# A change to a kernel

A Trainium2 kernel in Tile for eight cores. Each change is traced through the code before it is run; then its result is given, and at the end why.

## The inputs

From the reference program:

~~~python
kernel_name = 'mk_xattn_ffn_d1_seqx_r4_cf50e4'
~~~

The reference program's inputs, by name, type and shape, before any split over the cores:

~~~text
x: bfloat16 [2, 1024, 256]
ctx_1024: bfloat16 [2, 77, 256]
mask_1xSxS2_ff0: bfloat16 [1, 1024, 77]
L0_xattn_kernel_q: bfloat16 [256, 256]
L0_xattn_bias_q: bfloat16 [256]
L0_xattn_kernel_k: bfloat16 [256, 256]
L0_xattn_bias_k: bfloat16 [256]
L0_xattn_kernel_v: bfloat16 [256, 256]
L0_xattn_bias_v: bfloat16 [256]
L0_ffn_gate_w: bfloat16 [256, 32]
L0_ffn_shared_gate_w: bfloat16 [256, 512]
L0_ffn_shared_up_w: bfloat16 [256, 512]
L0_ffn_shared_down_w: bfloat16 [512, 256]
L0_ffn_routed_gate_w: bfloat16 [32, 256, 512]
L0_ffn_routed_up_w: bfloat16 [32, 256, 512]
L0_ffn_routed_down_w: bfloat16 [32, 512, 256]
~~~

## The kernel

This version passes the check below.

~~~python
import concourse.bass as bass
import concourse.tile as tile
from concourse import mybir
BF = mybir.dt.bfloat16
F16 = mybir.dt.float16
F32 = mybir.dt.float32
MD = mybir.dt.float32r
I32 = mybir.dt.int32
U32 = mybir.dt.uint32
ALU = mybir.AluOpType
ACT = mybir.ActivationFunctionType
AX = mybir.AxisListType
DRAM = bass.MemoryType.DRAM
PSUM = bass.MemoryType.PSUM
EIGHT = ("core_a", "core_b", "hbm")
FOUR = ("core_b", "hbm")
GROUP = [list(range(8))]
NOV = 2
NR = 4 + NOV
M128 = 1.5 * 2.0 ** 30
NKEY = 77
NK = 78
def input_shard_spec():
    return {
        "x": ("core_a", FOUR, None),
        "ctx_1024": ("core_a", None, None),
        "mask_1xSxS2_ff0": (None, FOUR, None),
        "L0_ffn_routed_gate_w": (EIGHT, None, None),
        "L0_ffn_routed_up_w": (EIGHT, None, None),
        "L0_ffn_routed_down_w": (EIGHT, None, None),
    }
def kernel(tc, ins, outs):
    nc = tc.nc
    V, S, G, PE, SP = nc.vector, nc.scalar, nc.gpsimd, nc.tensor, nc.sync
    out = outs[0]
    pidv = nc.vector.partition_id()
    with (
        tc.tile_pool(name="cst", bufs=1) as cst,
        tc.tile_pool(name="wk", bufs=1) as wk,
        tc.tile_pool(name="rot", bufs=2) as rot,
        tc.tile_pool(name="dram", bufs=1, space=DRAM) as dp,
        tc.tile_pool(name="ps", bufs=2, space=PSUM) as ps,
        tc.manual_schedule(),
    ):
        def load(eng, shape, src, name, pool=cst):
            t = pool.tile(shape, BF, name=name)
            eng.dma_start(out=t[:], in_=src)
            return t
        wq = load(SP, [128, 2, 256], ins["L0_xattn_kernel_q"][:].rearrange("(k p) d -> p k d", p=128), "wq")
        ctx = load(SP, [NKEY, 256], ins["ctx_1024"][0], "ctx")
        wkk = load(SP, [128, 2, 256], ins["L0_xattn_kernel_k"][:].rearrange("(k p) d -> p k d", p=128), "wkk")
        x = load(SP, [128, 2, 256], ins["x"][0].rearrange("(t p) f -> p t f", p=128), "x")
        wv = load(SP, [128, 2, 256], ins["L0_xattn_kernel_v"][:].rearrange("(k p) d -> p k d", p=128), "wv")
        bvr = load(SP, [1, 256], ins["L0_xattn_bias_v"][:].unsqueeze(0), "bvr")
        mask = load(SP, [128, 2, NKEY], ins["mask_1xSxS2_ff0"][0].rearrange("(t p) f -> p t f", p=128), "mask")
        gw = load(SP, [128, 2, 32], ins["L0_ffn_gate_w"][:].rearrange("(k p) e -> p k e", p=128), "gw")
        sg = load(SP, [128, 2, 512], ins["L0_ffn_shared_gate_w"][:].rearrange("(k p) i -> p k i", p=128), "sg")
        su = load(SP, [128, 2, 512], ins["L0_ffn_shared_up_w"][:].rearrange("(k p) i -> p k i", p=128), "su")
        sd = load(SP, [128, 4, 256], ins["L0_ffn_shared_down_w"][:].rearrange("(k p) i -> p k i", p=128), "sd")
        rg = cst.tile([128, 4, 2, 512], BF, name="rg")
        ru = cst.tile([128, 4, 2, 512], BF, name="ru")
        rd = cst.tile([128, 4, 4, 256], BF, name="rd")
        def routed_load(r, names="gud"):
            for n in names:
                dst, src, k = {"g": (rg, "L0_ffn_routed_gate_w", 2), "u": (ru, "L0_ffn_routed_up_w", 2),
                               "d": (rd, "L0_ffn_routed_down_w", 4)}[n]
                SP.dma_start(out=dst[:, r], in_=ins[src][r].rearrange("(k p) i -> p k i", p=128))
        routed_load(0)
        routed_load(1)
        tinyo = wk.tile([128, 2], F32, name="tinyo")
        tiny = wk.tile([128, 2], F32, name="tiny")
        V.memset(tiny[:], 0.0)
        S.activation(tinyo[:], tiny[:], ACT.Exp)
        onesb = cst.tile([128, 128], BF, name="onesb")
        V.memset(onesb[:], 1.0)
        V.tensor_copy(tiny[:, 0:1], onesb[:, bass.ds(pidv, 1)])
        ident = cst.tile([128, 128], BF, name="ident")
        G.affine_select(out=ident[:], in_=onesb[:], compare_op=ALU.is_equal, fill=0.0, base=0,
                        pattern=[[-1, 128]], channel_multiplier=1)
        bkc = load(G, [128, 2], ins["L0_xattn_bias_k"][:].rearrange("(k p) -> p k", p=128), "bkc")
        bq = load(G, [128, 2], ins["L0_xattn_bias_q"][:].rearrange("(k p) -> p k", p=128), "bq")
        bvc = load(G, [128, 2], ins["L0_xattn_bias_v"][:].rearrange("(k p) -> p k", p=128), "bvc")
        negc = cst.tile([128, 2], BF, name="negc")
        V.memset(negc[:], -1.0 / 256.0)
        mhalf = cst.tile([128, 2], F32, name="mhalf")
        V.memset(mhalf[:], -0.5)
        ctxT = wk.tile([128, 2, NK], BF, name="ctxT")
        V.memset(ctxT[:, :, NKEY:NK], 0.0)
        p = wk.tile([128, 2, NK], MD, name="p")
        V.memset(p[:].bitcast(F32)[:, :, NKEY:NK], 0.0)
        identf = cst.tile([128, 128], MD, name="identf")
        V.tensor_copy(identf[:], ident[:])
        ipi = cst.tile([128, 128], I32, name="ipi")
        G.iota(ipi[:], pattern=[[1, 128]], base=0, channel_multiplier=0)
        zerob = cst.tile([128, 128], BF, name="zerob")
        G.memset(zerob[:], 0.0)
        ntri = cst.tile([128, 128], BF, name="ntri")
        G.affine_select(out=ntri[:], in_=zerob[:], compare_op=ALU.is_gt, fill=-1.0, base=0,
                        pattern=[[1, 128]], channel_multiplier=-1)
        none = cst.tile([128, 128], BF, name="none")
        G.memset(none[:], -1.0)
        bkf = wk.tile([128, 2], F32, name="bkf")
        G.tensor_scalar(bkf[:], bkc[:], 1.0 / 16.0, None, op0=ALU.mult)
        tki = cst.tile([128, 16], I32, name="tki")
        G.iota(tki[:], pattern=[[128, 16]], base=0, channel_multiplier=1)
        m8 = cst.tile([128, 32, 8], F32, name="m8")
        iof = cst.tile([128, 32], F32, name="iof")
        tkf = cst.tile([128, 16], F32, name="tkf")
        iop = cst.tile([128, 128, 8], BF, name="iop")
        t1i = cst.tile([128, 8, 4], I32, name="t1i")
        t2i = cst.tile([128, 8, 4], I32, name="t2i")
        m4 = cst.tile([128, 8, 4], F32, name="m4")
        id4 = wk.tile([128, 4], F32, name="id4")
        xall = dp.tile([2048, 256], BF, name="xall")
        mall = wk.tile([128, 8, 36], F32, name="mall")
        sall = wk.tile([128, 8, 2], F32, name="sall")
        dall = dp.tile([NR * 1024, 256], BF, name="dall")
        fall = [wk.tile([128, 8, 256], BF, name=f"fall{t}") for t in range(2)]
        cc = tc.collective(replica_groups=GROUP, sems=5 + NR, shared_outs=[
            xall[:], mall[:], sall[:], dall[:], fall[0][:], fall[1][:]]).__enter__()
        sems = list(cc.sems)
        def bcast(dst, src, pattern, acquire):
            sem = sems.pop()
            inc = cc.remote_dma_broadcast_einops(dst, src, remote_sem=sem, repeat=pattern)
            cc.wait_inc(sem, inc, acquire=[acquire])
        def small(shape, dtype=F32, name="sm", tag="sm"):
            return ps.tile(shape, dtype, name=name, tag=tag)
        def fill(dst, n):
            for _ in range(n):
                PE.matmul(dst, lhsT=onesb[:, :dst.shape[0]], rhs=onesb[:, :dst.shape[-1]], start=True, stop=True)
        wps = small([128, 128], F32, "wps", tag="d")
        fill(wps[:], 17)
        wmp = small([128, 2], F32, "wmp", tag="g")
        for j in range(2):
            for k in range(2):
                PE.matmul(wmp[:, j:j + 1], lhsT=wq[:, k, j * 128:(j + 1) * 128], rhs=negc[:, 0:1],
                          start=k == 0, stop=k == 1)
        ctp = small([128, 2, 80], BF, "ctp")
        for k in range(2):
            PE.transpose(ctp[:, k, :NKEY], ctx[:, k * 128:(k + 1) * 128], ident[:NKEY, :NKEY])
        wqps = [small([128, 256], BF, "wqp", tag="ud"[j]) for j in range(2)]
        for j in range(2):
            for k in range(2):
                PE.transpose(wqps[j][:, k * 128:(k + 1) * 128], wq[:, k, j * 128:(j + 1) * 128], ident[:])
        wmn = wk.tile([128, 2], F32, name="wmn")
        wqT = wk.tile([128, 2, 256], MD, name="wqT")
        V.tensor_copy(wmn[:], wmp[:])
        S.copy(ctxT[:, :, :NKEY], ctp[:, :, :NKEY])
        S.activation(wqT[:, 0, :], wqps[0][:], ACT.Identity, bias=wmn[:, 0:1])
        V.tensor_scalar(wqT[:, 1, :], wqps[1][:], wmn[:, 1:2], None, op0=ALU.add)
        kpp = small([128, 2, NK], F32, "kpp", tag="g")
        for j in range(2):
            for k in range(2):
                PE.matmul(kpp[:, j, :], lhsT=wkk[:, k, j * 128:(j + 1) * 128], rhs=ctxT[:, k, :],
                          start=k == 0, stop=k == 1)
        xp = small([128, 2, 256], BF, "xp")
        Ap = small([128, 2, NK], F32, "Ap", tag="d")
        fill(Ap[:].rearrange("p a b -> p (a b)")[:, 0:128], 3)
        for k in range(2):
            for t in range(2):
                PE.transpose(xp[:, k, t * 128:(t + 1) * 128], x[:, t, k * 128:(k + 1) * 128], ident[:])
        st1 = wk.tile([128, 2, 6], F32, name="st1")
        mv1 = wk.tile([128, 2, 2], F32, name="mv1")
        xT = wk.tile([128, 2, 256], BF, name="xT")
        kpT = wk.tile([128, 2, NK], MD, name="kpT")
        S.activation(kpT[:, 0, :], kpp[:, 0, :], ACT.Identity, bias=bkf[:, 0:1], scale=1.0 / 16.0)
        V.tensor_scalar(kpT[:, 1, :], kpp[:, 1, :], 1.0 / 16.0, bkf[:, 1:2], op0=ALU.mult, op1=ALU.add)
        V.bn_stats(st1[:, 0, :], x[:, 0, :])
        V.bn_stats(st1[:, 1, :], x[:, 1, :])
        S.copy(xT[:], xp[:])
        for t in range(2):
            V.bn_aggr(mv1[:, t, :], st1[:, t, :])
        ve1 = wk.tile([128, 2], F32, name="ve1")
        V.tensor_scalar(ve1[:], mv1[:, :, 1], 1e-5, None, op0=ALU.add)
        bqb = wk.tile([128, 2, 128], MD, name="bqb")
        G.tensor_copy(bqb[:], bq[:].unsqueeze(2).to_broadcast([128, 2, 128]))
        bvf = wk.tile([128, 2], F32, name="bvf")
        G.tensor_copy(bvf[:], bvc[:])
        rstd1 = wk.tile([128, 2], F32, name="rstd1")
        G.tensor_tensor(rstd1[:], ve1[:], mhalf[:], op=ALU.pow)
        xc = wk.tile([128, 2, 256], F32, name="xc")
        for t in range(2):
            G.tensor_scalar(xc[:, t, :], x[:, t, :], mv1[:, t, 0:1], None, op0=ALU.subtract)
        G.tensor_scalar(iop[:], ipi[:].unsqueeze(2).to_broadcast([128, 128, 8]), -63.5, None, op0=ALU.add)
        G.memset(m8[:], 1.0)
        G.memset(m8[:, :, 0:1], 0.0)
        G.iota(t1i[:], pattern=[[128, 8], [1024, 4]], base=64, channel_multiplier=0)
        G.iota(t2i[:], pattern=[[128, 8], [0, 4]], base=3 * 1024 + 64, channel_multiplier=0)
        G.memset(m4[:], 1.0)
        G.memset(m4[:, :, 0:1], 0.0)
        for k in range(2):
            for j in range(2):
                PE.matmul(Ap[:, k, :], lhsT=wqT[:, j, k * 128:(k + 1) * 128], rhs=kpT[:, j, :],
                          start=j == 0, stop=j == 1)
        ccp = small([128, NK], F32, "ccp", tag="g")
        for j in range(2):
            PE.matmul(ccp[:], lhsT=bqb[:, j, :], rhs=kpT[:, j, :], start=j == 0, stop=j == 1)
        Ah = wk.tile([128, 2, NK], BF, name="Ah")
        Al = wk.tile([128, 2, NK], BF, name="Al")
        S.copy(Ah[:], Ap[:])
        V.tensor_tensor(Al[:], Ap[:], Ah[:], op=ALU.subtract)
        cm = wk.tile([128, 2, NKEY], F32, name="cm")
        V.tensor_tensor(cm[:], mask[:], ccp[:, :NKEY].unsqueeze(1).to_broadcast([128, 2, NKEY]), op=ALU.add)
        V.tensor_copy(iof[:], ipi[:, 0:32])
        V.tensor_copy(tkf[:], tki[:])
        V.tensor_copy(id4[:], iof[:, bass.ds(pidv * 4, 4)])
        vtp = small([128, 2, NK], F32, "vtp", tag="u")
        for j in range(2):
            for k in range(2):
                PE.matmul(vtp[:, j, :], lhsT=wv[:, k, j * 128:(j + 1) * 128], rhs=ctxT[:, k, :],
                          start=k == 0, stop=k == 1)
        vpT = wk.tile([128, 2, NK], MD, name="vpT")
        for j in range(2):
            S.activation(vpT[:, j, :], vtp[:, j, :], ACT.Identity, bias=bvf[:, j:j + 1])
        lgps = [small([128, NK], F32, "lgp") for t in range(2)]
        vpp = small([NK, 256], F32, "vpp", tag="g")
        fill(vpp[:, 0:128], 4)
        for t in range(2):
            for n, part in enumerate((Ah, Al)):
                for k in range(2):
                    PE.matmul(lgps[t][:], lhsT=xT[:, k, t * 128:(t + 1) * 128], rhs=part[:, k, :],
                              start=n == 0 and k == 0, stop=n == 1 and k == 1)
        gsp = small([128, 32], F32, "gsp", tag="d")
        for k in range(2):
            PE.matmul(gsp[:], lhsT=onesb[:], rhs=gw[:, k, :], start=k == 0, stop=k == 1)
        for k in range(2):
            PE.matmul(vpp[:], lhsT=ctxT[:, k, :], rhs=wv[:, k, :], start=k == 0, stop=False)
        PE.matmul(vpp[:], lhsT=onesb[:1, :NK], rhs=bvr[:], start=False, stop=True)
        psm = wk.tile([128, 2], F32, name="psm")
        lg = wk.tile([128, 2, NKEY], F32, name="lg")
        nmx = wk.tile([128, 2], F32, name="nmx")
        rsm = wk.tile([128, 2], F32, name="rsm")
        pT = wk.tile([NK, 2, 128], MD, name="pT")
        for t in range(2):
            V.scalar_tensor_tensor(lg[:, t, :], in0=lgps[t][:, :NKEY], scalar=rstd1[:, t:t + 1], in1=cm[:, t, :],
                                   op0=ALU.mult, op1=ALU.add)
            V.tensor_reduce(nmx[:, t:t + 1], lg[:, t, :], axis=AX.X, op=ALU.max, negate=True)
            S.activation(p[:, t, :NKEY], lg[:, t, :], ACT.Exp, bias=nmx[:, t:t + 1], scale=1.0,
                         accum_out=psm[:, t:t + 1])
        gc = wk.tile([128, 2, 32], MD, name="gc")
        gch = wk.tile([128, 2, 2, 32], BF, name="gch")
        for k in range(2):
            V.scalar_tensor_tensor(gc[:, k, :], in0=gsp[:], scalar=-1.0 / 256.0, in1=gw[:, k, :],
                                   op0=ALU.mult, op1=ALU.add)
        V.tensor_copy(gch[:, 0], gc[:].bitcast(F32))
        V.tensor_tensor(gch[:, 1], gc[:].bitcast(F32), gch[:, 0], op=ALU.subtract)
        vst = wk.tile([NK, 6], F32, name="vst")
        vmv = wk.tile([NK, 2], F32, name="vmv")
        vpx = wk.tile([NK, 258], MD, name="vpx")
        nvm = wk.tile([NK, 1], F32, name="nvm")
        ptps = [small([NK, 128], F32, "ptp", tag="du"[t]) for t in range(2)]
        fill(ptps[0][:], 8)
        PE.matmul(ptps[0][:], lhsT=p[:, 0, :], rhs=identf[:], start=True, stop=True)
        vgp = small([NK, 32], F32, "vgp", tag="g")
        for k in range(2):
            PE.matmul(vgp[:], lhsT=vpT[:, k, :], rhs=gc[:, k, :], start=k == 0, stop=k == 1)
        vgx = wk.tile([NK, 32], MD, name="vgx")
        S.copy(vgx[:], vgp[:])
        fill(ptps[1][:], 4)
        PE.matmul(ptps[1][:], lhsT=p[:, 1, :], rhs=identf[:], start=True, stop=True)
        xgp = small([128, 2, 32], F32, "xgp", tag="sm")
        for t in range(2):
            for n in range(2):
                for k in range(2):
                    PE.matmul(xgp[:, t, :], lhsT=xT[:, k, t * 128:(t + 1) * 128], rhs=gch[:, n, k, :],
                              start=n == 0 and k == 0, stop=n == 1 and k == 1)
        xg = wk.tile([128, 2, 32], F32, name="xg")
        S.copy(xg[:], xgp[:])
        rtps = [small([128, 32], F32, "rtp", tag=("u", "sm")[t]) for t in range(2)]
        rl = wk.tile([128, 2, 32], F32, name="rl")
        mx8 = wk.tile([128, 2, 8], F32, name="mx8")
        ix8 = wk.tile([128, 2, 8], U32, name="ix8")
        def router(t):
            V.scalar_tensor_tensor(rl[:, t, :], in0=rtps[t][:], scalar=rsm[:, t:t + 1], in1=xg[:, t, :],
                                   op0=ALU.mult, op1=ALU.add)
        V.reciprocal(rsm[:, 0:1], psm[:, 0:1])
        V.tensor_copy(pT[:, 0, :], ptps[0][:])
        V.bn_stats(vst[:], vpp[:])
        V.tensor_copy(pT[:, 1, :], ptps[1][:])
        V.reciprocal(rsm[:, 1:2], psm[:, 1:2])
        for t in range(2):
            fill(rtps[t][:], 8)
            PE.matmul(rtps[t][:], lhsT=pT[:, t, :], rhs=vgx[:], start=True, stop=True)
        V.bn_aggr(vmv[:], vst[:])
        router(0)
        V.tensor_scalar(nvm[:], vmv[:, 0:1], -1.0, None, op0=ALU.mult)
        S.activation(vpx[:, 0:256], vpp[:], ACT.Identity, bias=nvm[:, 0:1])
        V.max(mx8[:, 0, :], rl[:, 0, :])
        router(1)
        V.max_index(ix8[:, 0, :], mx8[:, 0, :], rl[:, 0, :])
        V.max(mx8[:, 1, :], rl[:, 1, :])
        V.tensor_copy(vpx[:, 256:258], vmv[:, 0:1].to_broadcast([NK, 2]))
        V.max_index(ix8[:, 1, :], mx8[:, 1, :], rl[:, 1, :])
        meta = wk.tile([128, 36], F32, name="meta")
        oh = wk.tile([128, 2, 32], BF, name="oh")
        V.tensor_copy(meta[:, 0:2], ix8[:, :, 0])
        V.tensor_tensor(oh[:], meta[:, 0:2].unsqueeze(2).to_broadcast([128, 2, 32]),
                        iof[:].unsqueeze(1).to_broadcast([128, 2, 32]), op=ALU.is_equal)
        ops_ = []
        fps3 = small([128, 128], F32, "fps3", tag="u")
        fill(fps3[:], 8)
        for t in range(2):
            op_ = small([128, 258], F32, "op_", tag="gd"[t])
            ops_.append(op_)
            PE.matmul(op_[:], lhsT=pT[:, t, :], rhs=vpx[:], start=True, stop=True)
        lrp = small([128, 3, 32], F32, "lrp", tag="u")
        PE.matmul(lrp[:, 0, :], lhsT=ntri[:], rhs=oh[:, 0, :], start=True, stop=False)
        PE.matmul(lrp[:, 0, :], lhsT=none[:], rhs=oh[:, 1, :], start=False, stop=True)
        PE.matmul(lrp[:, 1, :], lhsT=ntri[:], rhs=oh[:, 1, :], start=True, stop=True)
        PE.matmul(lrp[:, 2, :], lhsT=onesb[:], rhs=oh[:, 0, :], start=True, stop=False)
        PE.matmul(lrp[:, 2, :], lhsT=onesb[:], rhs=oh[:, 1, :], start=False, stop=True)
        fps = small([128, 128], F32, "fps")
        fill(fps[:], 68)
        x2 = wk.tile([128, 2, 256], F32, name="x2")
        x2b = wk.tile([128, 2, 256], BF, name="x2b")
        sq = wk.tile([128, 2, 256], BF, name="sq")
        vs2 = wk.tile([128, 2], F32, name="vs2")
        m2 = wk.tile([128, 2], F32, name="m2")
        def res2(t):
            V.scalar_tensor_tensor(x2[:, t, :], in0=ops_[t][:, 0:256], scalar=rsm[:, t:t + 1], in1=xc[:, t, :],
                                   op0=ALU.mult, op1=ALU.add)
            S.copy(x2b[:, t, :], x2[:, t, :])
        lrj = wk.tile([128, 2, 32], F32, name="lrj")
        V.scalar_tensor_tensor(lrj[:], in0=lrp[:, 0:2, :], scalar=-63.5, in1=oh[:], op0=ALU.add, op1=ALU.mult)
        V.tensor_reduce(meta[:, 2:4], lrj[:], axis=AX.X, op=ALU.add)
        S.copy(meta[:, 4:36], lrp[:, 2, :])
        bcast(mall[:], meta[:], "R p f -> S p R f", mall[:])
        for t in range(2):
            res2(t)
        bcast(xall[:].rearrange("(a p) f -> p a f", p=128), x2b[:], "R p a f -> S p (R a) f", xall[:])
        for t in range(2):
            S.activation(sq[:, t, :], x2[:, t, :], ACT.Square, accum_out=vs2[:, t:t + 1])
        ve2 = wk.tile([128, 2], F32, name="ve2")
        G.tensor_scalar(ve2[:], vs2[:], 1.0 / 256.0, 1e-5, op0=ALU.mult, op1=ALU.add)
        rstd2 = wk.tile([128, 2], F32, name="rstd2")
        G.tensor_tensor(rstd2[:], ve2[:], mhalf[:], op=ALU.pow)
        zz = wk.tile([128, 2], F32, name="zz")
        G.tensor_tensor(zz[:], mx8[:, :, 0], rstd2[:], op=ALU.mult)
        th = wk.tile([128, 2], F32, name="th")
        S.activation(th[:], zz[:], ACT.Tanh, scale=0.5)
        hb = [wk.tile([128, 256], BF, name="hb") for t in range(2)]
        S.activation(hb[0][:], x2[:, 0, :], ACT.Copy, scale=rstd2[:, 0:1])
        sc = wk.tile([128, 2], F32, name="sc")
        G.tensor_scalar(sc[:], th[:], 1.0, 0.5, op0=ALU.add, op1=ALU.mult)
        G.tensor_tensor(sc[:], sc[:], rstd2[:], op=ALU.mult)
        bcast(sall[:], sc[:], "R p f -> S p R f", sall[:])
        G.memset(rg[0:1, 2, 0, 0:1], 0.0)
        routed_load(2, "gu")
        S.activation(tinyo[:], hb[0][:, 0:2], ACT.Silu)
        cn4 = wk.tile([128, 4, 8], F32, name="cn4")
        oh4 = wk.tile([128, 8, 2, 4], F32, name="oh4")
        inc4 = wk.tile([128, 4, 8], F32, name="inc4")
        oh4f = oh4[:].rearrange("p c t e -> p (c t) e")
        w0 = wk.tile([128, 16, 4], F32, name="w0")
        r5 = wk.tile([128, 8, 2, 5], F32, name="r5")
        rk = wk.tile([128, 16], F32, name="rk")
        b128 = wk.tile([128, 16], F32, name="b128")
        pos = wk.tile([128, 16], BF, name="pos")
        PARTS = ((0, 6), (6, 12), (12, 16))
        A1 = [wk.tile([128, 128, b - a], BF, name=f"A1{a}") for a, b in PARTS]
        R0 = wk.tile([128, 16, 4], F16, name="R0")
        n4 = wk.tile([128, 4], F32, name="n4")
        v4 = wk.tile([128, 4], F32, name="v4")
        x4 = wk.tile([128, 4], F32, name="x4")
        c4 = wk.tile([128, 16, 4], F32, name="c4")
        co = wk.tile([128, 16], F32, name="co")
        M = wk.tile([128, 16, NR], F32, name="M")
        b4 = b128[:].unsqueeze(2).to_broadcast([128, 16, 4])
        V.tensor_copy(cn4[:], mall[:, :, bass.ds(pidv * 4 + 4, 4)].rearrange("p c e -> p e c"))
        G.tensor_copy(r5[:, :, :, 4], mall[:, :, 2:4])
        V.tensor_tensor(oh4[:], mall[:, :, 0:2].unsqueeze(3).to_broadcast([128, 8, 2, 4]),
                        id4[:].unsqueeze(1).unsqueeze(1).to_broadcast([128, 8, 2, 4]), op=ALU.is_equal)
        V.tensor_tensor_scan(inc4[:].rearrange("p e c -> p (e c)"), m8[:, 0:4, :].rearrange("p e c -> p (e c)"),
                             cn4[:].rearrange("p e c -> p (e c)"), 0.0, op0=ALU.mult, op1=ALU.add)
        V.tensor_tensor(w0[:], oh4f, tkf[:].unsqueeze(2).to_broadcast([128, 16, 4]), op=ALU.mult)
        V.tensor_tensor(r5[:, :, :, 0:4], inc4[:].rearrange("p e c -> p c e").unsqueeze(2).to_broadcast([128, 8, 2, 4]),
                        oh4[:], op=ALU.mult)
        V.tensor_scalar(n4[:], inc4[:, :, 7], -64.5, M128, op0=ALU.add, op1=ALU.add)
        V.tensor_reduce(rk[:], r5[:].rearrange("p c t e -> p (c t) e"), axis=AX.X, op=ALU.add)
        V.tensor_scalar(n4[:], n4[:], M128, 0.0, op0=ALU.subtract, op1=ALU.max)
        V.tensor_scalar(b128[:], rk[:], M128, M128, op0=ALU.add, op1=ALU.subtract)
        V.tensor_tensor_scan(v4[:], onesb[:, 0:4], n4[:], 0.0, op0=ALU.mult, op1=ALU.add)
        V.tensor_tensor(pos[:], rk[:], b128[:], op=ALU.subtract)
        V.scalar_tensor_tensor(R0[:], in0=b4, scalar=0.0, in1=w0[:], op0=ALU.is_equal, op1=ALU.mult)
        for (a, b), A in zip(PARTS, A1):
            V.tensor_tensor(A[:], iop[:, :, 0:b - a], pos[:, a:b].unsqueeze(1).to_broadcast([128, 128, b - a]),
                            op=ALU.is_equal)
        V.tensor_tensor(x4[:], v4[:], n4[:], op=ALU.subtract)
        V.tensor_tensor(c4[:], oh4f, x4[:].unsqueeze(1).to_broadcast([128, 16, 4]), op=ALU.mult)
        V.tensor_reduce(co[:], c4[:], axis=AX.X, op=ALU.add)
        def bycol(dst, R):
            for (a, b), A in zip(PARTS, A1):
                for c in range(a, b):
                    PE.matmul(dst[:], lhsT=A[:, :, c - a], rhs=R[:, c, :], start=c == 0, stop=c == 15)
        fps2 = small([128, 128], F32, "fps")
        ixp = small([128, 4], F32, "ixp")
        bycol(ixp, R0)
        idx = wk.tile([128, NR], U32, name="idx")
        V.tensor_copy(idx[:, 0:4], ixp[:])
        V.tensor_tensor(co[:], co[:], b128[:], op=ALU.add)
        V.scalar_tensor_tensor(M[:, :, 0:4], in0=b4, scalar=0.0, in1=oh4f, op0=ALU.is_equal, op1=ALU.mult)
        V.scalar_tensor_tensor(co[:], in0=b128[:], scalar=0.0, in1=co[:], op0=ALU.is_gt, op1=ALU.mult)
        for j in range(NOV):
            V.tensor_scalar(M[:, :, 4 + j], co[:], 128.0 * (j + 1), None, op0=ALU.is_equal)
        gts = []
        def gather(r):
            Gt = rot.tile([128, 256], BF, name="Gt", bufs=NR)
            G.indirect_dma_start(out=Gt[:], out_offset=None, in_=xall[:],
                                 in_offset=bass.IndirectOffsetOnAxis(ap=idx[:, r:r + 1], axis=0))
            gts.append(Gt)
        gather(0)
        G.memset(rd[0:1, 2, 0, 0:1], 0.0)
        routed_load(2, "d")
        routed_load(3)
        for r in range(1, 4):
            gather(r)
        def ffn_gu(xT_, wg, wu):
            gp = ps.tile([128, 4, 128], F32, name="gp", tag="g")
            up = ps.tile([128, 4, 128], F32, name="up", tag="u")
            for m in range(4):
                for k in range(2):
                    PE.matmul(gp[:, m, :], lhsT=wg(k, m), rhs=xT_[:, k, :], start=k == 0, stop=k == 1)
            for m in range(4):
                for k in range(2):
                    PE.matmul(up[:, m, :], lhsT=wu(k, m), rhs=xT_[:, k, :], start=k == 0, stop=k == 1)
            return gp, up
        def ffn_h(gp, up):
            gs = rot.tile([128, 4, 128], BF, name="gs")
            S.activation(gs[:], gp[:], ACT.Silu)
            hT = rot.tile([128, 4, 128], BF, name="hT")
            V.tensor_tensor(hT[:], gs[:], up[:], op=ALU.mult)
            return hT
        def ffn_d(hT, wd):
            dps = small([128, 256], F32, "dps", tag="d")
            for m in range(4):
                PE.matmul(dps[:], lhsT=hT[:, m, :], rhs=wd(m), start=m == 0, stop=m == 3)
            return dps
        h2T = wk.tile([128, 2, 2, 128], BF, name="h2T")
        def h2_(t):
            h2p = small([128, 2, 128], BF, "h2p")
            for k in range(2):
                PE.transpose(h2p[:, k, :], hb[t][:, k * 128:(k + 1) * 128], ident[:])
            S.copy(h2T[:, t], h2p[:])
        h2_(0)
        c32 = wk.tile([128, 32, 8], F32, name="c32")
        S.copy(c32[:], mall[:, :, 4:36].rearrange("p c e -> p e c"))
        R2 = wk.tile([128, 16, NOV + NR], F16, name="R2")
        V.tensor_tensor(R2[:, :, 0:NOV], M[:, :, 4:NR], tkf[:].unsqueeze(2).to_broadcast([128, 16, NOV]), op=ALU.mult)
        V.tensor_tensor(R2[:, :, NOV:].rearrange("p (c t) r -> p c t r", t=2),
                        M[:].rearrange("p (c t) r -> p c t r", t=2),
                        sall[:].unsqueeze(3).to_broadcast([128, 8, 2, NR]), op=ALU.mult)
        fill(fps2[:], 16)
        sw = (lambda k, m: sg[:, k, m * 128:(m + 1) * 128], lambda k, m: su[:, k, m * 128:(m + 1) * 128])
        sgu = ffn_gu(h2T[:, 0, :, :], *sw)
        ixo = small([128, NOV + NR], F32, "ixo")
        bycol(ixo, R2)
        V.tensor_copy(idx[:, 4:NR], ixo[:, 0:NOV])
        scs = wk.tile([128, NR], F32, name="scs")
        V.tensor_copy(scs[:], ixo[:, NOV:])
        for r in range(4, NR):
            gather(r)
        dgs = [rot.tile([128, 128], F16, name="dg", bufs=NR) for r in range(NR)]
        def mkdg(r):
            V.tensor_scalar(dgs[r][:], ident[:], scs[:, r:r + 1], None, op0=ALU.mult)
        basef = wk.tile([128, 2, 256], F32, name="basef")
        def base(t, dps):
            V.scalar_tensor_tensor(m2[:, t:t + 1], in0=ops_[t][:, 256:257], scalar=rsm[:, t:t + 1],
                                   in1=mv1[:, t, 0:1], op0=ALU.mult, op1=ALU.add)
            V.scalar_tensor_tensor(basef[:, t, :], in0=dps[:], scalar=m2[:, t:t + 1], in1=x2[:, t, :],
                                   op0=ALU.add, op1=ALU.add)
        mkdg(0)
        mkdg(1)
        shT = ffn_h(*sgu)
        eo = wk.tile([128, NOV, 4], F32, name="eo")
        for j in range(NOV):
            V.tensor_scalar(eo[:, j, :], v4[:], 128.0 * j, None, op0=ALU.is_le)
        eos = wk.tile([128, NOV], F32, name="eos")
        V.tensor_reduce(eos[:], eo[:], axis=AX.X, op=ALU.add)
        eoi = wk.tile([128, NOV], I32, name="eoi")
        for r in range(2, NR):
            mkdg(r)
        V.tensor_scalar(eoi[:], eos[:], 3.0, None, op0=ALU.min)
        e32 = wk.tile([128, 32, 8], F32, name="e32")
        n32 = wk.tile([128, 32], F32, name="n32")
        v32 = wk.tile([128, 32], F32, name="v32")
        tab = wk.tile([128, 3, 32], F32, name="tab")
        ow = wk.tile([128, 2, 3, 32], F32, name="ow")
        owr = wk.tile([128, 2, 3], F32, name="owr")
        ork = wk.tile([128, 2], F32, name="ork")
        ob = wk.tile([128, 2], F32, name="ob")
        od = wk.tile([128, 2], F32, name="od")
        orow = wk.tile([128, 2], U32, name="orow")
        own_ops = [
            lambda: V.tensor_tensor_scan(e32[:].rearrange("p e c -> p (e c)"), m8[:].rearrange("p e c -> p (e c)"),
                                         c32[:].rearrange("p e c -> p (e c)"), 0.0, op0=ALU.mult, op1=ALU.add),
            lambda: V.tensor_copy(tab[:, 1, :], t1i[:].rearrange("p a b -> p (a b)")),
            lambda: V.tensor_scalar(n32[:], e32[:, :, 7], -64.5, M128, op0=ALU.add, op1=ALU.add),
            lambda: V.tensor_copy(tab[:, 0, :], e32[:, :, bass.ds(pidv, 1)].rearrange("p e o -> p (e o)")),
            lambda: V.tensor_scalar(n32[:], n32[:], M128, 0.0, op0=ALU.subtract, op1=ALU.max),
            lambda: V.tensor_tensor_scan(v32[:], m4[:].rearrange("p a b -> p (a b)"), n32[:], 0.0,
                                         op0=ALU.mult, op1=ALU.add),
            lambda: V.tensor_tensor(v32[:], v32[:], n32[:], op=ALU.subtract),
            lambda: V.scalar_tensor_tensor(tab[:, 2, :], in0=v32[:], scalar=8.0,
                                           in1=t2i[:].rearrange("p a b -> p (a b)"), op0=ALU.mult, op1=ALU.add),
            lambda: V.tensor_tensor(ow[:], oh[:].unsqueeze(2).to_broadcast([128, 2, 3, 32]),
                                    tab[:].unsqueeze(1).to_broadcast([128, 2, 3, 32]), op=ALU.mult),
            lambda: V.tensor_reduce(owr[:], ow[:], axis=AX.X, op=ALU.add),
            lambda: V.tensor_tensor(ork[:], owr[:, :, 0], meta[:, 2:4], op=ALU.add),
            lambda: V.tensor_scalar(ob[:], ork[:], M128, M128, op0=ALU.add, op1=ALU.subtract),
            lambda: V.scalar_tensor_tensor(od[:], in0=ob[:], scalar=8.0, in1=owr[:, :, 2], op0=ALU.mult, op1=ALU.add),
            lambda: V.tensor_tensor(od[:], od[:], owr[:, :, 1], op=ALU.subtract),
            lambda: V.scalar_tensor_tensor(od[:], in0=ob[:], scalar=0.0, in1=od[:], op0=ALU.is_gt, op1=ALU.mult),
            lambda: V.tensor_tensor(od[:], od[:], owr[:, :, 1], op=ALU.add),
            lambda: V.tensor_tensor(od[:], od[:], ob[:], op=ALU.subtract),
            lambda: V.scalar_tensor_tensor(od[:], in0=ork[:], scalar=-0.5, in1=od[:], op0=ALU.add, op1=ALU.add),
            lambda: V.tensor_copy(orow[:], od[:]),
        ]
        def own(n):
            for _ in range(min(n, len(own_ops))):
                own_ops.pop(0)()
        gTs, gus, hTs = {}, {}, {}
        def weights(r):
            if r < 4:
                return (lambda k, m: rg[:, r, k, m * 128:(m + 1) * 128],
                        lambda k, m: ru[:, r, k, m * 128:(m + 1) * 128], lambda m: rd[:, r, m, :])
            ev = nc.tensor.value_load(eoi[0:1, r - 4:r - 3], min_val=0, max_val=3)
            return (lambda k, m: rg[:, bass.ds(ev, 1), k, m * 128:(m + 1) * 128].rearrange("p o f -> p (o f)"),
                    lambda k, m: ru[:, bass.ds(ev, 1), k, m * 128:(m + 1) * 128].rearrange("p o f -> p (o f)"),
                    lambda m: rd[:, bass.ds(ev, 1), m, :].rearrange("p o f -> p (o f)"))
        def tp_(r):
            tp = small([128, 2, 128], F32, "tp")
            for k in range(2):
                PE.matmul(tp[:, k, :], lhsT=gts[r][:, k * 128:(k + 1) * 128], rhs=dgs[r][:], start=True, stop=True)
            gT = rot.tile([128, 2, 128], BF, name="gT", bufs=3)
            V.tensor_copy(gT[:], tp[:])
            gTs[r] = gT
        ws = {}
        def gu_(r):
            ws[r] = weights(r)
            gus[r] = ffn_gu(gTs[r], *ws[r][:2])
        def h_(r):
            hTs[r] = ffn_h(*gus[r])
        def d_out(r, dps):
            dsb = rot.tile([128, 256], BF, name="dsb", bufs=3)
            S.copy(dsb[:], dps[:])
            drow = dall[r * 1024:(r + 1) * 1024, :]
            bcast(drow.rearrange("(c p) f -> p c f", p=128), dsb[:].unsqueeze(1), "R p o f -> S p (R o) f", drow)
        def d_(r):
            d_out(r, ffn_d(hTs[r], ws[r][2]))
        def gu_d_(r):
            wg, wu, _ = ws[r + 1] = weights(r + 1)
            gp = ps.tile([128, 4, 128], F32, name="gp", tag="g")
            up = ps.tile([128, 4, 128], F32, name="up", tag="u")
            dps = small([128, 256], F32, "dps", tag="d")
            for m in range(4):
                for k in range(2):
                    PE.matmul(gp[:, m, :], lhsT=wg(k, m), rhs=gTs[r + 1][:, k, :], start=k == 0, stop=k == 1)
            for m in range(4):
                PE.matmul(dps[:], lhsT=hTs[r][:, m, :], rhs=ws[r][2](m), start=m == 0, stop=m == 3)
                for k in range(2):
                    PE.matmul(up[:, m, :], lhsT=wu(k, m), rhs=gTs[r + 1][:, k, :], start=k == 0, stop=k == 1)
            gus[r + 1] = gp, up
            gs = rot.tile([128, 4, 128], BF, name="gs")
            S.activation(gs[:], gp[:], ACT.Silu)
            d_out(r, dps)
            hTs[r + 1] = rot.tile([128, 4, 128], BF, name="hT")
            V.tensor_tensor(hTs[r + 1][:], gs[:], up[:], op=ALU.mult)
        fill(fps2[:], 8)
        tp_(0)
        gu_(0)
        tp_(1)
        h_(0)
        base(0, ffn_d(shT, lambda m: sd[:, m, :]))
        for r in range(NR):
            if r + 2 < NR:
                tp_(r + 2)
            if 4 <= r + 1 < NR:
                gu_d_(r)
            else:
                if r + 1 < NR:
                    gu_(r + 1)
                    h_(r + 1)
                d_(r)
            own(4)
        S.activation(hb[1][:], x2[:, 1, :], ACT.Copy, scale=rstd2[:, 1:2])
        h2_(1)
        base(1, ffn_d(ffn_h(*ffn_gu(h2T[:, 1, :, :], *sw)), lambda m: sd[:, m, :]))
        own(99)
        Fs = []
        for t in range(2):
            F = rot.tile([128, 256], BF, name="F")
            Fs.append(F)
            G.indirect_dma_start(out=F[:], out_offset=None, in_=dall[:],
                                 in_offset=bass.IndirectOffsetOnAxis(ap=orow[:, t:t + 1], axis=0))
        for t in range(2):
            fin = rot.tile([128, 256], BF, name="fin")
            V.tensor_tensor(fin[:], Fs[t][:], basef[:, t, :], op=ALU.add)
            bcast(fall[t][:], fin[:], "R p f -> S p R f", fall[t][:])
            SP.dma_start(out=out[:].flatten_outer_dims().rearrange("(c t p) f -> t p c f", t=2, p=128)[t],
                         in_=fall[t][:])
~~~

## The check

Each version is built for the chip and then run in the instruction-level simulator with its race detector on. The run must end, and the outputs must be finite and agree with the reference within bounds. A version can fail by a data race, a semaphore race, a deadlock, NaN or inf, wrong values, a read of memory that it has not written, or a refusal by the build. The simulator fills memory that was never written with NaN and refuses most reads of bytes that still belong to an earlier tile. Tile gives a tile its slot at its first write; tiles of one tag take their slots in the order in which the code first writes them, while other ready work may be reordered; a deadlock over slots is found when the kernel is built.

## Change 1, to the kernel above

~~~diff
--- before.py
+++ after.py
@@ -129,7 +129,7 @@
             for _ in range(n):
                 PE.matmul(dst, lhsT=onesb[:, :dst.shape[0]], rhs=onesb[:, :dst.shape[-1]], start=True, stop=True)
         wps = small([128, 128], F32, "wps", tag="d")
-        fill(wps[:], 17)
+        fill(wps[:], 18)
         wmp = small([128, 2], F32, "wmp", tag="g")
         for j in range(2):
             for k in range(2):
@@ -148,10 +148,11 @@
         S.copy(ctxT[:, :, :NKEY], ctp[:, :, :NKEY])
         S.activation(wqT[:, 0, :], wqps[0][:], ACT.Identity, bias=wmn[:, 0:1])
         V.tensor_scalar(wqT[:, 1, :], wqps[1][:], wmn[:, 1:2], None, op0=ALU.add)
-        kpp = small([128, 2, NK], F32, "kpp", tag="g")
+        kpps = [small([128, NK], F32, "kpp", tag="gu"[j]) for j in range(2)]
+        fill(kpps[0][:], 1)
         for j in range(2):
             for k in range(2):
-                PE.matmul(kpp[:, j, :], lhsT=wkk[:, k, j * 128:(j + 1) * 128], rhs=ctxT[:, k, :],
+                PE.matmul(kpps[j][:], lhsT=wkk[:, k, j * 128:(j + 1) * 128], rhs=ctxT[:, k, :],
                           start=k == 0, stop=k == 1)
         xp = small([128, 2, 256], BF, "xp")
         Ap = small([128, 2, NK], F32, "Ap", tag="d")
@@ -159,12 +160,13 @@
         for k in range(2):
             for t in range(2):
                 PE.transpose(xp[:, k, t * 128:(t + 1) * 128], x[:, t, k * 128:(k + 1) * 128], ident[:])
+        fill(Ap[:].rearrange("p a b -> p (a b)")[:, 0:128], 1)
         st1 = wk.tile([128, 2, 6], F32, name="st1")
         mv1 = wk.tile([128, 2, 2], F32, name="mv1")
         xT = wk.tile([128, 2, 256], BF, name="xT")
-        kpT = wk.tile([128, 2, NK], MD, name="kpT")
-        S.activation(kpT[:, 0, :], kpp[:, 0, :], ACT.Identity, bias=bkf[:, 0:1], scale=1.0 / 16.0)
-        V.tensor_scalar(kpT[:, 1, :], kpp[:, 1, :], 1.0 / 16.0, bkf[:, 1:2], op0=ALU.mult, op1=ALU.add)
+        kpT = [wk.tile([128, NK], MD, name="kpT") for j in range(2)]
+        S.activation(kpT[0][:], kpps[0][:], ACT.Identity, bias=bkf[:, 0:1], scale=1.0 / 16.0)
+        V.tensor_scalar(kpT[1][:], kpps[1][:], 1.0 / 16.0, bkf[:, 1:2], op0=ALU.mult, op1=ALU.add)
         V.bn_stats(st1[:, 0, :], x[:, 0, :])
         V.bn_stats(st1[:, 1, :], x[:, 1, :])
         S.copy(xT[:], xp[:])
@@ -190,11 +192,11 @@
         G.memset(m4[:, :, 0:1], 0.0)
         for k in range(2):
             for j in range(2):
-                PE.matmul(Ap[:, k, :], lhsT=wqT[:, j, k * 128:(k + 1) * 128], rhs=kpT[:, j, :],
+                PE.matmul(Ap[:, k, :], lhsT=wqT[:, j, k * 128:(k + 1) * 128], rhs=kpT[j][:],
                           start=j == 0, stop=j == 1)
         ccp = small([128, NK], F32, "ccp", tag="g")
         for j in range(2):
-            PE.matmul(ccp[:], lhsT=bqb[:, j, :], rhs=kpT[:, j, :], start=j == 0, stop=j == 1)
+            PE.matmul(ccp[:], lhsT=bqb[:, j, :], rhs=kpT[j][:], start=j == 0, stop=j == 1)
         Ah = wk.tile([128, 2, NK], BF, name="Ah")
         Al = wk.tile([128, 2, NK], BF, name="Al")
         S.copy(Ah[:], Ap[:])
@@ -214,7 +216,7 @@
             S.activation(vpT[:, j, :], vtp[:, j, :], ACT.Identity, bias=bvf[:, j:j + 1])
         lgps = [small([128, NK], F32, "lgp") for t in range(2)]
         vpp = small([NK, 256], F32, "vpp", tag="g")
-        fill(vpp[:, 0:128], 4)
+        fill(vpp[:, 0:128], 6)
         for t in range(2):
             for n, part in enumerate((Ah, Al)):
                 for k in range(2):
@@ -249,14 +251,14 @@
         vpx = wk.tile([NK, 258], MD, name="vpx")
         nvm = wk.tile([NK, 1], F32, name="nvm")
         ptps = [small([NK, 128], F32, "ptp", tag="du"[t]) for t in range(2)]
-        fill(ptps[0][:], 8)
+        fill(ptps[0][:], 12)
         PE.matmul(ptps[0][:], lhsT=p[:, 0, :], rhs=identf[:], start=True, stop=True)
         vgp = small([NK, 32], F32, "vgp", tag="g")
         for k in range(2):
             PE.matmul(vgp[:], lhsT=vpT[:, k, :], rhs=gc[:, k, :], start=k == 0, stop=k == 1)
         vgx = wk.tile([NK, 32], MD, name="vgx")
         S.copy(vgx[:], vgp[:])
-        fill(ptps[1][:], 4)
+        fill(ptps[1][:], 6)
         PE.matmul(ptps[1][:], lhsT=p[:, 1, :], rhs=identf[:], start=True, stop=True)
         xgp = small([128, 2, 32], F32, "xgp", tag="sm")
         for t in range(2):
@@ -310,7 +312,7 @@
         PE.matmul(lrp[:, 2, :], lhsT=onesb[:], rhs=oh[:, 0, :], start=True, stop=False)
         PE.matmul(lrp[:, 2, :], lhsT=onesb[:], rhs=oh[:, 1, :], start=False, stop=True)
         fps = small([128, 128], F32, "fps")
-        fill(fps[:], 68)
+        fill(fps[:], 56)
         x2 = wk.tile([128, 2, 256], F32, name="x2")
         x2b = wk.tile([128, 2, 256], BF, name="x2b")
         sq = wk.tile([128, 2, 256], BF, name="sq")
@@ -328,8 +330,10 @@
         for t in range(2):
             res2(t)
         bcast(xall[:].rearrange("(a p) f -> p a f", p=128), x2b[:], "R p a f -> S p (R a) f", xall[:])
-        for t in range(2):
-            S.activation(sq[:, t, :], x2[:, t, :], ACT.Square, accum_out=vs2[:, t:t + 1])
+        r5 = wk.tile([128, 8, 2, 5], F32, name="r5")
+        S.activation(sq[:, 0, :], x2[:, 0, :], ACT.Square, accum_out=vs2[:, 0:1])
+        S.copy(r5[:, :, :, 4], mall[:, :, 2:4])
+        S.activation(sq[:, 1, :], x2[:, 1, :], ACT.Square, accum_out=vs2[:, 1:2])
         ve2 = wk.tile([128, 2], F32, name="ve2")
         G.tensor_scalar(ve2[:], vs2[:], 1.0 / 256.0, 1e-5, op0=ALU.mult, op1=ALU.add)
         rstd2 = wk.tile([128, 2], F32, name="rstd2")
@@ -352,7 +356,6 @@
         inc4 = wk.tile([128, 4, 8], F32, name="inc4")
         oh4f = oh4[:].rearrange("p c t e -> p (c t) e")
         w0 = wk.tile([128, 16, 4], F32, name="w0")
-        r5 = wk.tile([128, 8, 2, 5], F32, name="r5")
         rk = wk.tile([128, 16], F32, name="rk")
         b128 = wk.tile([128, 16], F32, name="b128")
         pos = wk.tile([128, 16], BF, name="pos")
@@ -367,7 +370,6 @@
         M = wk.tile([128, 16, NR], F32, name="M")
         b4 = b128[:].unsqueeze(2).to_broadcast([128, 16, 4])
         V.tensor_copy(cn4[:], mall[:, :, bass.ds(pidv * 4 + 4, 4)].rearrange("p c e -> p e c"))
-        G.tensor_copy(r5[:, :, :, 4], mall[:, :, 2:4])
         V.tensor_tensor(oh4[:], mall[:, :, 0:2].unsqueeze(3).to_broadcast([128, 8, 2, 4]),
                         id4[:].unsqueeze(1).unsqueeze(1).to_broadcast([128, 8, 2, 4]), op=ALU.is_equal)
         V.tensor_tensor_scan(inc4[:].rearrange("p e c -> p (e c)"), m8[:, 0:4, :].rearrange("p e c -> p (e c)"),
~~~

### Trace

1. Hunks in order.
 - `fill(wps[:], 18)`: one more matmul into `wps`, PSUM tag "d".
 - `kpp` [128, 2, 78] on tag "g" becomes `kpps`, two [128, 78] tiles on tags "g" and "u"; one fill into `kpps[0]`; the K-projection matmuls write `kpps[j][:]`.
 - One more fill into `Ap` after the `xp` transposes.
 - `kpT`, one wk tile [128, 2, 78], becomes a list of two wk tiles [128, 78], both `name="kpT"`; its two writers are retargeted.
 - The `Ap` and `ccp` matmuls read `kpT[j][:]`.
 - Fill counts: `vpp` 4→6, `ptps[0]` 8→12, `ptps[1]` 4→6, `fps` 68→56.
 - `r5` is allocated earlier; column 4 is written by `S.copy` between the two Square activations instead of by `G.tensor_copy`.

2. Fill counts. `fill` issues matmuls with `start=True, stop=True` from `onesb`, written by `V.memset(onesb[:], 1.0)`. `wps` and `fps` are never read. On `vpp` and `ptps[t]` the real group follows on the same queue with `start=True` first. The Trainium skill says a matmul that starts a group clears the written bits of its bank and quadrants and overwrites, so 4, 6, 8 or 12 fills leave the same values. On `fps`, 56 instead of 68 changes only time. Closed.

3. Extra fill into `Ap`. It covers flat columns 0 to 127 of 156, before any real `Ap` matmul. Later `PE.matmul(Ap[:, 0, :], ... start=j == 0)` restarts columns 0..77, and k=1 restarts 78..155. Each group finishes before the next starts, so clearing the bank's bits does no harm. Closed.

4. PSUM slots for `kpps`. Pool `ps` has two buffers per tag, each padded to a bank.
 - Tag "g" first writes: `wmp`, `kpps[0]`, `ccp`. As before, `kpps[0]` stands second; `ccp` is third and needs `wmp` released, whose last reader is `V.tensor_copy(wmn[:], wmp[:])`.
 - Tag "u": `wqps[0]`, then `kpps[1]`, then `vtp`. `vtp` needs `wqps[0]` released, read by `S.activation(wqT[:, 0, :], ...)`, queued on S earlier.
 - Next on "u" is `ptps[1]`, taking the slot of `kpps[1]`, whose reader is the `V.tensor_scalar` that writes `kpT[1]`.
 The tag strings come from `"gu"[j]`, valid for j=0,1. The new fill on `kpps[0]` has lhsT [128,128] and rhs [128,78], matching a [128,78] output, and the group's k=0 matmul restarts it. PSUM allocation adds no cycle of its own.

5. Operands of the new writers. `S.activation(kpT[0][:], kpps[0][:], ACT.Identity, bias=bkf[:, 0:1], scale=1.0 / 16.0)` reads PSUM on ScalarE and writes SBUF. `V.tensor_scalar(kpT[1][:], kpps[1][:], ...)` does so on VectorE. Both are legal and of shape [128,78]. Two banks let the two engines read apart.

6. Slots of `kpT`. The pool is `tc.tile_pool(name="wk", bufs=1)`, and both tiles come from `wk.tile([128, NK], MD, name="kpT")` with no `tag` and no `bufs`. Question: do they have two addresses or one? Tiles of one tag share `bufs` slots, and the tag defaults to the name. The code agrees: `dgs` is a comprehension over `name="dg"` with `bufs=NR`, `Gt` likewise, while the wk lists that must live together vary the name (`name=f"fall{t}"`, `name=f"A1{a}"`). So the two `kpT` tiles share one slot.

7. The one existing wk list with a repeated name is `hb`. `hb[0]` is written early and last read by the transposes in `h2_(0)`; `hb[1]` is first written after the round loop, by `S.activation(hb[1][:], ...)`. Their lifetimes are disjoint in program order, so one slot serves both. The question for `kpT` is whether the lifetimes are disjoint too.

8. Trace of `kpT` in code order:
 - S writes `kpT[0]`, its first write, and takes the only slot.
 - V writes `kpT[1]`, its first write. It needs the slot, so it waits for the release of `kpT[0]`, which depends on every accessor of `kpT[0]`.
 - PE k=0, j=0 reads `kpT[0]`.
 - PE k=0, j=1 reads `kpT[1]`.
 - PE k=1, j=0 reads `kpT[0]` again.
 - PE k=1, j=1 reads `kpT[1]`.
 - PE `ccp` j=0 reads `kpT[0]`, its last access; j=1 reads `kpT[1]`.

9. The cycle. The V write of `kpT[1]` waits for the `ccp` j=0 matmul. That matmul follows the `Ap` k=0, j=1 matmul on the TensorE queue, and the Trainium skill says matmuls start and complete in program order. The k=0, j=1 matmul needs the data written by V into `kpT[1]`. V waits on PE and PE waits on V.

10. Could reordering escape it? `tc.manual_schedule()` suggests code order stands. Even with free order, running both j=0 matmuls of `Ap` and the `ccp` j=0 matmul first would be required. In `Ap`, k=1 j=0 uses `start=True` in the same bank as the open k=0 group; that would break the same-bank order of writes to one tile. No allowed order is printed that frees the slot. The suspicion stands: a slot deadlock, which is found when the kernel is built.

11. Remaining place: `r5`. `S.copy(r5[:, :, :, 4], mall[:, :, 2:4])` writes [128,8,2] from [128,8,2], after `bcast(mall[:], ...)` with its `acquire`. V later fills columns 0:4, and the reduce over all five follows. The S stream now waits for `mall` before the second Square, hence before `sall` is sent. Each core's `mall` and `xall` sends stand earlier in the code and need nothing from that copy, so no cross-core circle appears. All bytes of `r5` are written before the reduce. Closed.

12. SBUF growth is nil: two tiles of 312 bytes replace one of 624, and with one slot it is less. No space concern.

13. Weighing. Fills, PSUM tags and `r5` close. The single `kpT` slot with interleaved readers is met on every schedule and comes before any numeric result, so the forecast is a deadlock over slots at build. The residual doubt is only whether same-named tiles of a comprehension share a tag, which `bufs=NR` on `dg` supports.

Verdict before the run: it deadlocks (chance of passing: 5 in 100).

### Result

The version deadlocked.

~~~text
concourse.bass_interp.DeadlockException: Deadlock detected!
Tile kpT_259 (needed by I-261, InstTensorScalarPtr from kernel.py::169) is waiting for a slot of tag 'kpT' (without tag= or offset=, a tile's tag is its name) of pool 'wk' (bufs=1); all of that tag's slots are held by kpT_258.
If the tiles on a line above must be live at the same time, raise bufs= for their tag or give some of them another tag.
Core 0, ins I-262, InstBNStats from kernel.py::170 deadlocked waiting for instruction I-261, InstTensorScalarPtr from kernel.py::169 to start in instruction I-262
Core 0, ins I-263, InstBNStats from kernel.py::171 deadlocked waiting for instruction I-262, InstBNStats from kernel.py::170 to start in instruction I-263
Core 0, ins I-265, InstBNStatsAggregate from kernel.py::174 deadlocked waiting for instruction I-262, InstBNStats from kernel.py::170 to complete in instruction I-265
Core 0, ins I-265, InstBNStatsAggregate from kernel.py::174 deadlocked waiting for instruction I-263, InstBNStats from kernel.py::171 to start in instruction I-265
Core 0, ins I-266, InstBNStatsAggregate from kernel.py::174 deadlocked waiting for instruction I-263, InstBNStats from kernel.py::171 to complete in instruction I-266
Core 0, ins I-266, InstBNStatsAggregate from kernel.py::174 deadlocked waiting for instruction I-265, InstBNStatsAggregate from kernel.py::174 to start in instruction I-266
Core 0, ins I-268, InstTensorScalarPtr from kernel.py::176 deadlocked waiting for instruction I-265, InstBNStatsAggregate from kernel.py::174 to complete in instruction I-268
Core 0, ins I-268, InstTensorScalarPtr from kernel.py::176 deadlocked waiting for instruction I-266, InstBNStatsAggregate from kernel.py::174 to complete in instruction I-268
Core 0, ins I-274, InstTensorTensor from kernel.py::182 deadlocked waiting for instruction I-268, InstTensorScalarPtr from kernel.py::176 to complete in instruction I-274
Core 0, ins I-276, InstTensorScalarPtr from kernels/tile_own_a1
~~~

## Trying a fix

Steps 6, 8 and 9 found this fault. The message's kpT_259, needed by I-261, is kpT[1], written by V.tensor_scalar; kpT_258, which holds the only slot of tag 'kpT' in pool 'wk' (bufs=1), is kpT[0]. The repair has to supply two slots for two live tiles.

~~~diff
--- before.py
+++ after.py
@@ -165,5 +165,5 @@
         mv1 = wk.tile([128, 2, 2], F32, name="mv1")
         xT = wk.tile([128, 2, 256], BF, name="xT")
-        kpT = [wk.tile([128, NK], MD, name="kpT") for j in range(2)]
+        kpT = [wk.tile([128, NK], MD, name=f"kpT{j}") for j in range(2)]
         S.activation(kpT[0][:], kpps[0][:], ACT.Identity, bias=bkf[:, 0:1], scale=1.0 / 16.0)
         V.tensor_scalar(kpT[1][:], kpps[1][:], 1.0 / 16.0, bkf[:, 1:2], op0=ALU.mult, op1=ALU.add)
~~~

The names kpT0 and kpT1 give two tags with one slot each, so the VectorE write waits for no release of kpT[0]. SBUF holds 2 × 312 = 624 bytes of data per partition, as before the change, plus any padding. A second fault might hide behind this one: the tag "u" turn of kpps[1] or the r5 copy on ScalarE. Steps 4 and 11 cleared both, so a pass is likely. Chance of passing: 90 in 100.

The patched version passed the check.

The pass confirms that separate slots for the two `kpT` tiles remove the slot deadlock, and that nothing the first fault hid fails the check; the patched version was not run on a chip. The patch cures the fault, adds no order and gives up no part of the change. No run tested the `r5` move, the `kpps` split or the fill counts alone. `hb` also repeats a name, but its two uses are disjoint and need no mending.

## Why change 1 failed

Without `tag=` or `offset=` a tile's tag is its name, and tiles of one tag that pass no `bufs` of their own share the pool's `bufs` slots: one in `wk`. With one slot, a later tile of the tag can be written only after the earlier one's last reader. Here the last reader of `kpT[0]` is the `ccp` matmul with j=0, which stands on the TensorE queue behind the `Ap` matmul that reads `kpT[1]`, so the write of `kpT[1]` and that matmul wait for each other. The rule comes from the default tag, which the message also states. Before the change `kpT` was one tile, [128, 2, NK], so both halves lived in the same slot and neither waited for the other's release.

On a chip. The build stops while the instructions are being ordered, so no program exists and nothing reaches a chip.

The trace in hindsight. Steps 6, 8 and 9 decided it and hold. The doubt left in step 13, whether same-named tiles of a comprehension share a tag, is settled by the message. Step 10 leaned partly on a guess about reordering under `tc.manual_schedule()`; the first run shows that the cycle was not escaped. The pass of the patched version agrees with steps 4 and 11, which found no further fault in the PSUM turns or in `r5`.

To carry over. Count how many tiles of one tag must be live at the same time, and compare that with the tag's `bufs`. Where there are more, raise `bufs` or give some of them another name or tag. A shared slot is safe from deadlock only if no access of the earlier tile has to wait for the later tile's write, directly or through queue order; the interleaved readers of the two `kpT` halves break this.
